# A change to a kernel

A Trainium2 kernel in raw Bass. Each change is traced through the code before it is run; then its result is given, and at the end why.

## The inputs

From the reference program:

~~~python
kernel_name = 'mk_vit_tower_cls_d2_tok_img512_r4_6244b1'
~~~

The reference program's inputs, by name, type and shape:

~~~text
x: float32 [32, 3, 64, 64]
cls_tok: float32 [1, 1, 128]
L0_tok_W: float32 [128, 768]
L0_tok_b: float32 [128]
L0_attn_wq: complex64 [8, 16, 16]
L0_attn_wk: complex64 [8, 16, 16]
L0_attn_wv: complex64 [8, 16, 16]
L0_attn_w1: complex64 [128, 128]
L0_attn_w2: complex64 [128, 128]
L0_attn_gn_scale: float32 [128]
L0_attn_gn_bias: float32 [128]
L0_ffn_gate_w: float32 [8, 128]
L0_ffn_gate_b: float32 [8]
L0_ffn_sw1: float32 [2, 512, 128]
L0_ffn_sb1: float32 [2, 512]
L0_ffn_sw2: float32 [2, 128, 512]
L0_ffn_sb2: float32 [2, 128]
L0_ffn_rw1: float32 [8, 512, 128]
L0_ffn_rb1: float32 [8, 512]
L0_ffn_rw2: float32 [8, 128, 512]
L0_ffn_rb2: float32 [8, 128]
L1_attn_w_qkv: float32 [128, 1536]
L1_attn_b_qkv: float32 [1536]
L1_attn_th1: float32 [8, 8]
L1_attn_th2: float32 [8, 8]
L1_attn_w_out: float32 [512, 128]
L1_attn_b_out: float32 [128]
L1_ffn_Wg: float32 [128, 32]
L1_ffn_W1: float32 [32, 128, 128]
L1_ffn_b1: float32 [32, 128]
L1_ffn_W2: float32 [32, 128, 128]
L1_ffn_b2: float32 [32, 128]
~~~

## The kernel

This version passes the check below. Parts that the changes do not touch are left out, as marked.

~~~python
from contextlib import ExitStack
import numpy as np
import concourse.bass as bass
from concourse import mybir
F32 = mybir.dt.float32
I32 = mybir.dt.int32
U32 = mybir.dt.uint32
F32R = mybir.dt.float32r
BF16 = mybir.dt.bfloat16
ALU = mybir.AluOpType
ACT = mybir.ActivationFunctionType
AX = mybir.AxisListType
B, S, D = 32, 17, 128
T = B * S
IMGS = 7
GT = IMGS * S
G = -(-T // GT)
KC = 6
H, E16 = 8, 16
EA, FF, FC = 10, 512, 4
NS = 2
ER = EA - NS
WR = 2 * ER + NS
DH = 64
HALF = T // 2
HC = 4
EM = 32
CAP = int(np.ceil(1.25 * 2 * T / EM))
SLOTS = CAP + CAP % 2
CHUNK = 8
QS = EM // CHUNK
# ... lines 32 to 39 stand in the diff
def rows(g):
    return min(GT, T - g * GT)
def cols(g):
    return slice(g * GT, g * GT + rows(g))
def build(nc, dram, out):
    with ExitStack() as ctx:
        def sb(name, shape, dt=F32):
            return ctx.enter_context(nc.sbuf_tensor(name, shape, dt))
        def sb_in(scope, name, shape, dt=F32):
            return scope.enter_context(nc.sbuf_tensor(name, shape, dt))
        def sem(name):
            return ctx.enter_context(nc.semaphore(name))
        ps = ctx.enter_context(nc.psum_tensor("ps", [128, 8, 512], F32))
        ident = sb("ident", [128, 128])
        gate_w = sb("gate_w", [128, ER])
        gate_b = sb("gate_b", [GT, ER])
        iota = sb("iota", [GT, EM])
        b1_cols = sb("b1_cols", [128, EA * FC])
        b2_rows = sb("b2_rows", [WR, D])
        one = sb("one", [128, 1])
        filler = sb("filler", [128, 512], BF16)
        minus_half = sb("minus_half", [GT, 1])
        ln_var = sb("ln_var", [GT, G])
        own_sel = sb("own_sel", [WR, ER])
# ... lines 64 to 67 left out
        th1 = sb("th1", [GT, H * H])
        th2 = sb("th2", [HC * S, 2, H])
        sel_m = sb("sel_m", [GT, S])
# ... lines 71 to 75 left out
        before = sb("before", [GT, GT], BF16)
# ... lines 77 to 86 left out
        xT = sb("xT", [128, T])
# ... lines 88 to 104 left out
        mix_w = sb("mix_w", [GT, H, H, S])
        mix2_w = sb("mix2_w", [HC * S, 2, H, S])
# ... lines 107 to 130 left out
        with ExitStack() as retention:
            patchesT = sb_in(retention, "patchesT", [128, KC, T])
            patch_w = sb_in(retention, "patch_w", [128, KC, D])
            w_proj = sb_in(retention, "w_proj", [128, 6, 128])
            w_vg = sb_in(retention, "w_vg", [128, 3 * D])
            w_ret_out = sb_in(retention, "w_ret_out", [128, D])
            gn_scale = sb_in(retention, "gn_scale", [GT, D])
# ... lines 138 to 157 stand in the diff
            embed_rows = sb_in(retention, "embed_rows", [2, D])
        with ExitStack() as hidden0:
            hid = sb_in(hidden0, "hid", [128, 2, FC, T])
            hid_hi = sb_in(hidden0, "hid_hi", [128, 2, FC, T], F32R)
            hid_lo = sb_in(hidden0, "hid_lo", [128, 2, FC, T], F32R)
            xT_hi = sb_in(hidden0, "xT_hi", [128, T], F32R)
            xT_lo = sb_in(hidden0, "xT_lo", [128, T], F32R)
# ... lines 165 to 176 left out
        disp = sb("disp", [GT, 2, G, CW], F32R)
        mhid = sb("mhid", [128, QS, CHUNK // 2, 3 * SLOTS])
# ... lines 179 to 185 stand in the diff
        loaded = {n: sem("ld_" + n) for n in small}
        w1_loaded = [sem(f"w1_loaded{s}") for s in range(2)]
        w2_loaded = [sem(f"w2_loaded{s}") for s in range(2)]
        patches_loaded = [sem(f"patches_loaded{c}") for c in range(KC)]
        zeroed = sem("zeroed")
# ... lines 191 to 196 left out
        aggr_ready = sem("aggr_ready")
        xn_turned = sem("xn_turned")
# ... lines 199 to 205 stand in the diff
        vg_out = sem("vg_out")
        s_done = sem("s_done")
# ... lines 208 to 224 stand in the diff
        ret_done = sem("ret_done")
        logits_done = sem("logits_done")
# ... lines 227 to 236 left out
        xT_hi_ready = sem("xT_hi_ready")
        xT_lo_ready = sem("xT_lo_ready")
# ... lines 239 to 249 left out
        mixw_ready = sem("mixw_ready")
# ... lines 251 to 269 left out
        h_joined = sem("h_joined")
# ... lines 271 to 296 left out
        def here(eng, *names):
            for n in names:
                eng.wait_ge(loaded[n], 16)
        def halves(ap):
            return ap.rearrange("p (a n) -> p a n", a=2)
        @blk.sync
        def _(sp):
            def load(name, dst, src):
                sp.dma_start(dst, src).then_inc(loaded[name], 16)
            load("patch_w", patch_w[:], dram["patch_w"])
            for c in range(KC):
                sp.dma_start(patchesT[:, c, :], dram["patchesT"][:, c, :]).then_inc(patches_loaded[c], 16)
            load("ident", ident[:], dram["ident"])
# ... lines 310 to 316 stand in the diff
            load("w_qkv", w_qkv[:], dram["w_qkv"])
            load("w_out", w_out[:], dram["w_out"])
            load("gate_w", gate_w[:], dram["gate_w"])
            load("gate_b", gate_b[:], dram["gate_b"].partition_broadcast(GT))
# ... lines 321 to 327 stand in the diff
            load("b_qk", b_qk[:], dram["b_qk"])
            load("b_v", b_v[:], dram["b_v"].partition_broadcast(GT))
            load("b_out", b_out[:], dram["b_out"].partition_broadcast(GT))
            load("block", block[:], dram["block"])
# ... lines 332 to 353 left out
        @blk.gpsimd
        def _(pool):
# ... lines 356 to 363 stand in the diff
            nc.gpsimd.memset(ones_r[:].bitcast(F32), 1.0)
            nc.gpsimd.memset(one[:], 1.0)
            nc.gpsimd.memset(minus_half[:], -0.5)
            nc.gpsimd.memset(w_rows[:].bitcast(F32), 1.0).then_inc(zeroed, 1)
            load("embed_rows", embed_rows[:], dram["embed_rows"])
            load("embed_ind", embed_ind[:], dram["embed_ind"])
# ... lines 370 to 377 stand in the diff
            pool.wait_ge(zeroed, 1)
            rstd(0)
# ... lines 380 to 387 stand in the diff
                    pool.wait_ge(up_done, e * FC - FC)
                nc.gpsimd.tensor_tensor(w1_hi[slot][:], w1_slot[slot][:], one[:].to_broadcast([128, FF]),
                                        ALU.mult).then_inc(w1_hi_ready, 1)
                pool.wait_ge(w1_hi_ready, e + 1)
                nc.gpsimd.tensor_tensor(w1_lo[slot][:], w1_slot[slot][:], w1_hi[slot][:].bitcast(F32),
                                        ALU.subtract).then_inc(w1_split, 1)
            def split_w2(e, slot, w_use, spent):
                pool.wait_ge(w2_loaded[slot], w_use)
                if spent is not None:
                    pool.wait_ge(down_done, spent)
                nc.gpsimd.tensor_tensor(w2_hi[slot][:], w2_slot[slot][:],
                                        one[:].unsqueeze(2).to_broadcast([128, FC, D]), ALU.mult).then_inc(w2_hi_ready, 1)
# ... lines 400 to 434 stand in the diff
                                        hid_hi[:, 0, 2 * p:2 * p + 2, :].bitcast(F32),
                                        ALU.subtract).then_inc(hid_lo0_ready, 1)
            split_w1(2, 0, 32, True)
            split_w1(3, 1, 32, True)
            split_w2(2, 0, 32, 2)
            with pool.Fori(0, (EA - 4) // 2) as k:
                split_w1(k * 2 + 4, 0, k * 16 + 48, True)
                split_w2(k * 2 + 3, 1, k * 16 + 32, k * 4 + 6)
# ... lines 443 to 448 stand in the diff
            nc.gpsimd.memset(buf[:, :, CW:], 0.0)
            nc.gpsimd.memset(mhid[:], 0.0).then_inc(gaps_zero, 1)
            pool.wait_ge(x_split, 1)
# ... lines 452 to 502 stand in the diff
                for c in range(FC):
                    act.wait_ge(up_done, e * FC + (c + 1))
                    if split is not None and c % 2 == 0:
                        act.wait_ge(split[0], split[1] + c // 2)
                    nc.scalar.activation(halves(hid[:, parity, c]), ps[:, 2 * (c % 2):2 * (c % 2) + 2, 0:HALF],
                                         ACT.Gelu, bias=b1_cols[:, bass.ds(e * FC + c, 1)]).then_inc(hid_ready, 1)
# ... lines 509 to 524 left out
            for u in range(8):
                act.wait_ge(qk_done, u + 1)
                dst = qT[:, u, :] if u < 4 else k1T[:, u - 4, :]
# ... lines 528 to 555 left out
            nc.scalar.copy(x_hi[:], xn[:]).then_inc(x_split, 1)
            act.wait_ge(shifted, 2)
            nc.scalar.activation(probs[:], probs[:], ACT.Exp).then_inc(exp_ready, 1)
            for g in range(G):
                act.wait_ge(w_turned, G + g + 1)
                nc.scalar.copy(slotT[:, cols(g)], ps[0:EM, 3 + g % 4, 0:rows(g)]).then_inc(wT_ready, 1)
            def gathered(q):
                act.wait_ge(gather_done, q + 1)
                nc.scalar.copy(buf[:, q % 2, 0:CW], ps[:, 0, 0:CW]).then_inc(buf_ready, 1)
            gathered(0)
            for g in range(G):
                act.wait_ge(w_turned, 2 * G + g + 1)
                nc.scalar.copy(weightT[0:EM, cols(g)], ps[0:EM, 3 + g % 4, 0:rows(g)]).then_inc(wT_ready, 1)
            here(act, "moe_b1")
            for q in range(QS):
# ... lines 571 to 582 left out
                nc.scalar.copy(o_hi[:, q], ps[0:PAIR, 3, :]).then_inc(mout_hi, 1)
            act.wait_ge(combined, QS)
            nc.scalar.copy(halves(yT[:]), ps[:, 6:8, 0:HALF]).then_inc(yT_ready, 1)
        @blk.vector
        def _(dve):
            steps = [0]
            def step(ins):
# ... lines 590 to 602 stand in the diff
            def aggregate(nth, g):
                dve.wait_ge(stats_ready, nth * G + g + 1)
                nc.vector.bn_aggr(mv[:, g, :], bn[:, g, :]).then_inc(aggr_ready, 1)
            def variance(nth, g):
                dve.wait_ge(aggr_ready, nth * G + g + 1)
                nc.vector.tensor_scalar(ln_var[:, g:g + 1], mv[:, g, 1:2], EPS, None,
                                        ALU.add).then_inc(var_ready, 1)
            def normalise(nth, g):
                dve.wait_ge(rstd_ready, nth * G + g + 1)
                nc.vector.tensor_scalar(xn[:, g, :], h[:, g, :], mv[:, g, 0:1], ln_rstd[:, g:g + 1],
                                        ALU.subtract, ALU.mult).then_inc(xn_ready, 1)
            def layernorm(nth, join):
                for t in range(G + 4):
                    if t < G:
                        join(t).then_inc(h_joined, 1)
                    for late, piece in ((1, stats), (2, aggregate), (3, variance), (4, normalise)):
                        if 0 <= t - late < G:
                            piece(nth, t - late)
            def top2(n_experts, nth):
# ... lines 622 to 624 left out
                nc.vector.tensor_tensor(p, p, r_max[:].unsqueeze(2).to_broadcast(shape),
                                        ALU.subtract).then_inc(shifted, 1)
                dve.wait_ge(exp_ready, nth)
# ... lines 628 to 642 left out
                ins = nc.vector.tensor_tensor(picked[:, :, 0:n_experts], picked[:, :, 0:n_experts],
                                              second[:, :, 0:n_experts], ALU.add)
                if nth == 2:
                    ins.then_inc(picked_ready, 1)
                    dve.wait_ge(picked_ready, 1)
# ... lines 648 to 729 stand in the diff
            nc.vector.tensor_tensor(probs[:, 0:G - 1, 0:ER],
                                    ps[0:GT, 4, 0:(G - 1) * ER].rearrange("p (g e) -> p g e", e=ER),
                                    gate_b[:].unsqueeze(1).to_broadcast([GT, G - 1, ER]), ALU.add)
# ... lines 733 to 737 left out
            nc.vector.tensor_tensor(w_rows[:, :, ER:2 * ER], weight[:, :, 0:ER],
                                    w_rows[:, :, 0:ER].bitcast(F32), ALU.subtract).then_inc(weight_ready, 1)
            def low(e, parity, p):
                dve.wait_ge(hid_hi_ready, e * 2 + (p + 1))
                nc.vector.tensor_tensor(hid_lo[:, parity, 2 * p:2 * p + 2, :], hid[:, parity, 2 * p:2 * p + 2, :],
                                        hid_hi[:, parity, 2 * p:2 * p + 2, :].bitcast(F32),
                                        ALU.subtract).then_inc(hid_lo_ready, 1)
            def spread_weights(first, last_):
                for x in range(first, last_):
                    dve.wait_ge(w_all_done, x + 1)
                    nc.vector.tensor_copy(halves(w_all[:, x, :]), ps[:, 6:8, 0:HALF]).then_inc(w_all_out, 1)
            def combine0(e, parity):
                for a in range(2):
                    half = slice(a * HALF, (a + 1) * HALF)
                    dve.wait_ge(down_done, e * 2 + (3 + a))
                    nc.vector.tensor_tensor(scaled[:, half], ps[:, 6 - 2 * parity + a, 0:HALF],
                                            w_all[:, bass.ds(e - NS, 1), half].rearrange("p a n -> p (a n)"),
                                            ALU.mult).then_inc(scaled_ready, 1)
                    dve.wait_ge(scaled_ready, e * 2 + (a - 3))
                    nc.vector.tensor_tensor(acc[:, half], acc[:, half], scaled[:, half],
                                            ALU.add).then_inc(down_used, 1)
            for g in range(G):
                dve.wait_ge(w_turned, g + 1)
                nc.vector.tensor_copy(w_rowsT[:, cols(g)], ps[0:WR, 4 + g % 4, 0:rows(g)]).then_inc(wT_ready, 1)
# ... lines 762 to 801 left out
            def mask_dots(g):
# ... lines 803 to 805 left out
                for p in range(2):
                    dve.wait_ge(dots_done, 2 * g + p + 1)
                    src = ps[0:n, p, 0:4 * GT].rearrange("p (c n) -> p c n", c=4)[:, :, 0:n]
# ... lines 809 to 816 left out
            for i in range(G + 3):
# ... lines 818 to 849 left out
                if 0 <= i - 1 < G:
# ... lines 851 to 855 left out
                    for p in range(2):
                        src = ps[0:m, 5, 0:H * S].rearrange("p (h m) -> p h m", h=H)[:, 4 * p:4 * p + 4]
# ... lines 858 to 973 left out
            for g in range(G):
                n = rows(g)
                dve.wait_ge(y_turned, g + 1)
                nc.vector.scalar_tensor_tensor(ymoe[0:n, g, :], ps[0:n, g, 0:D], kept[0:n, g:g + 1],
                                               h[0:n, g, :], ALU.mult, ALU.add).then_inc(result_ready, 1)
        @blk.tensor
        def _(pe):
            def mm(out_, lhsT, rhs, first=True, last=True):
                return nc.tensor.matmul(out_, lhsT, rhs, start=first, stop=last)
            def turn(ready, base, src, turned, evacuated, after=False, bank=5, banks=2, groups=range(G), between=None,
                     fill_bank=None):
                for g in groups:
                    n = rows(g)
                    pe.wait_ge(ready, base[g])
                    if g >= banks or after:
                        pe.wait_ge(evacuated[0], evacuated[1] + max(g + 1 - banks, 0))
                    nc.tensor.transpose(ps[0:src.shape[2], bank + g % banks, 0:n], src[0:n, g, :],
                                        ident[0:n, 0:n]).then_inc(turned, 1)
                    if between is not None and g >= 1:
                        between(g - 1)
                    if fill_bank is not None and g < G - 1:
                        fill(2, fill_bank)
            def turn_tokens(layer, groups=range(G), between=None):
                turn(xn_ready, [layer * G + g + 1 for g in range(G)], xn, xn_turned, (xT_ready, layer * G),
                     bank=TURN_BANK[layer], banks=2, groups=groups, between=between, fill_bank=FILL_BANK[layer])
            def fill(count, bank):
                for _ in range(count):
                    mm(ps[:, bank, :], filler[:, 0:128], filler[:])
# ... lines 1002 to 1010 left out
            for g in range(G):
                n = rows(g)
                mm(ps[0:n, g, 0:D], patchesT[:, KC - 1, cols(g)], patch_w[:, KC - 1, :], False, False)
                mm(ps[0:n, g, 0:D], embed_ind[:, 0:n], embed_rows[:], False, True).then_inc(embed_done, 1)
# ... lines 1015 to 1091 stand in the diff
                        pe.wait_ge(w1_split, e + 1)
                    if not (peeled_first and c < 2):
                        pe.wait_ge(hid_ready, e * FC + (c - 1))
                    parts = ((w1_hi, xT_hi), (w1_lo, xT_hi), (w1_hi, xT_lo))
                    for i, (w, x) in enumerate(parts):
                        if peeled_first and c == 0 and i == 2:
                            pe.wait_ge(xT_lo_ready, G)
# ... lines 1099 to 1385 left out
            for g in range(G):
                nc.tensor.transpose(ps[0:rows(g), g, 0:D], yT[:, cols(g)], ident[:]).then_inc(y_turned, 1)
def lay_out(i):
# ... lines 1389 to 1404 left out
    for hh in range(H):
# ... lines 1406 to 1417 left out
    gammas = (1.0 - np.exp(np.linspace(np.log(1.0 / 512.0), np.log(1.0 / 32.0), H))).astype(f)
    at = np.arange(GT)
    same = at[:, None] // S == at[None, :] // S
# ... lines 1421 to 1426 stand in the diff
    w1 = np.concatenate([i["L0_ffn_sw1"], i["L0_ffn_rw1"]])
    w2 = np.concatenate([i["L0_ffn_sw2"], i["L0_ffn_rw2"]])
# ... lines 1429 to 1462 left out
    dram = {k: nc.dram_tensor("in_" + k, v.shape, mybir.dt.from_np(v.dtype), kind="ExternalInput").ap()
            for k, v in arrays.items()}
# ... lines 1465 to 1468 left out
~~~

## The check

Each version is built for the chip and then run in the instruction-level simulator with its race detector on. The run must end, and the outputs must be finite and agree with the reference within bounds. A version can fail by a data race, a semaphore race, a deadlock, NaN or inf, wrong values, a read of memory that it has not written, or a refusal by the build. The simulator fills memory that was never written with NaN and refuses most reads of bytes that still belong to an earlier tile.

## Change 1, to the kernel above

~~~diff
--- before.py
+++ after.py
@@ -32,8 +32,9 @@
 CW = CHUNK * SLOTS
 PAIR = 2 * SLOTS
 FAR = 64
-TURN_BANK = (5, 5, 5, 0)
-FILL_BANK = (7, 7, 7, 2)
+TURN_BANK = (5, 0, 5, 0)
+FILL_BANK = (7, None, 7, 2)
+VG_BANKS = (5, 6, 7, 5, 6)
 RSQRT_SEED = 0x5F3759DF
 V_BANKS = (4, 7, 3, 6)
 EPS = 1e-5
@@ -138,20 +139,19 @@
             gn_bias = sb_in(retention, "gn_bias", [GT, D])
             decay = sb_in(retention, "decay", [GT, 4, 2, GT])
             kT = sb_in(retention, "kT", [128, 2, T])
-            q_own = sb_in(retention, "q_own", [128, 4, 4, T])
+            qT0 = sb_in(retention, "qT0", [128, 2, 2, T])
+            centre_w = sb_in(retention, "centre_w", [128, D // 2])
+            sq = sb_in(retention, "sq", [GT, 2, H, E16 + 1])
             vg = sb_in(retention, "vg", [GT, G, 3 * D])
             sd = sb_in(retention, "sd", [GT, 2, 4, 2, 2, GT])
-            y = sb_in(retention, "y", [GT, G, D])
-            yc = sb_in(retention, "yc", [GT, G, D])
+            z = sb_in(retention, "z", [GT, G, D])
+            gate_t = sb_in(retention, "gate_t", [GT, G, D])
             gate = sb_in(retention, "gate", [GT, G, D])
             gate_s = sb_in(retention, "gate_s", [GT, G, D])
             gate_o = sb_in(retention, "gate_o", [GT, G, D])
             yT_raw = sb_in(retention, "yT_raw", [128, 2, 2, GT])
-            gn_bn = sb_in(retention, "gn_bn", [GT, G * H, 6])
-            gn_mv = sb_in(retention, "gn_mv", [GT, G * H, 2])
             gn_var = sb_in(retention, "gn_var", [GT, G * H])
             gn_rstd = sb_in(retention, "gn_rstd", [GT, G * H])
-            gn_tmp = sb_in(retention, "gn_tmp", [GT, G * H])
             zT = sb_in(retention, "zT", [128, T])
             sign = sb_in(retention, "sign", [128, 1])
             embed_ind = sb_in(retention, "embed_ind", [2, GT])
@@ -179,7 +179,7 @@
         o_hi = sb("o_hi", [PAIR, QS, 4 * D], F32R)
         o_lo = sb("o_lo", [PAIR, QS, 4 * D], F32R)
         small = ["patch_w", "embed_ind", "embed_rows", "ident", "w_proj", "w_vg", "w_ret_out",
-                 "gn_scale", "gn_bias", "sign", "decay", "gate_w", "gate_b", "iota", "b1_cols", "b2_rows", "own_sel",
+                 "gn_scale", "gn_bias", "sign", "decay", "centre_w", "gate_w", "gate_b", "iota", "b1_cols", "b2_rows", "own_sel",
                  "w_qkv", "b_qk", "b_v", "th1", "th2", "sel_m", "w_out", "b_out", "block",
                  "block_scaled", "router_w", "before", "ones", "moe_b1", "moe_b2",
                  "slot_row", "slot_col", "pair_sel", "own_row", "m1", "m2"]
@@ -199,7 +199,6 @@
         xT_ready = sem("xT_ready")
         proj_done = sem("proj_done")
         proj_out = sem("proj_out")
-        q_zeroed = sem("q_zeroed")
         filler_ready = sem("filler_ready")
         q_out = sem("q_out")
         vg_done = sem("vg_done")
@@ -208,17 +207,16 @@
         s_out = sem("s_out")
         y_done = sem("y_done")
         yT_out = sem("yT_out")
-        yh_turned = sem("yh_turned")
-        gn_mean_ready = sem("gn_mean_ready")
-        centred = sem("centred")
-        gn_step = sem("gn_step")
-        gated = sem("gated")
-        y_out = sem("y_out")
-        gexp_ready = sem("gexp_ready")
-        gexp1_ready = sem("gexp1_ready")
-        grecip_ready = sem("grecip_ready")
-        pool_step = sem("pool_step")
+        gate_step = sem("gate_step")
+        gn_halved = sem("gn_halved")
         gates_ready = sem("gates_ready")
+        tanh_ready = sem("tanh_ready")
+        yc_done = sem("yc_done")
+        sq_ready = sem("sq_ready")
+        gvar_ready = sem("gvar_ready")
+        grstd_ready = sem("grstd_ready")
+        yc_gated = sem("yc_gated")
+        z_scaled = sem("z_scaled")
         z_ready = sem("z_ready")
         z_turned = sem("z_turned")
         zT_ready = sem("zT_ready")
@@ -310,7 +308,9 @@
             load("w_proj", w_proj[:], dram["w_proj"])
             load("w_vg", w_vg[:], dram["w_vg"])
             load("decay", decay[:], dram["decay"])
+            load("centre_w", centre_w[:], dram["centre_w"])
             load("w_ret_out", w_ret_out[:], dram["w_ret_out"])
+            load("own_sel", own_sel[:], dram["own_sel"])
             for s in range(2):
                 sp.dma_start(w1_slot[s][:], dram["w1"][:, s, :]).then_inc(w1_loaded[s], 16)
                 sp.dma_start(w2_slot[s][:], dram["w2"][:, s]).then_inc(w2_loaded[s], 16)
@@ -321,7 +321,6 @@
             load("iota", iota[:], dram["iota"])
             load("b1_cols", b1_cols[:], dram["b1_cols"])
             load("b2_rows", b2_rows[:], dram["b2_rows"])
-            load("own_sel", own_sel[:], dram["own_sel"])
             load("th1", th1[:], dram["th1"].partition_broadcast(GT))
             load("th2", th2[:], dram["th2"])
             load("sel_m", sel_m[:], dram["sel_m"])
@@ -356,8 +355,7 @@
             def load(name, dst, src):
                 pool.dma_start(dst, src).then_inc(loaded[name], 16)
             nc.gpsimd.memset(h[:, G - 1, :], 0.0)
-            nc.gpsimd.memset(vg[:, G - 1, :], 0.0)
-            nc.gpsimd.memset(y[:, G - 1, :], 0.0)
+            nc.gpsimd.memset(sq[:, :, :, E16:E16 + 1], EPS)
             nc.gpsimd.memset(probs[:], 0.0)
             nc.gpsimd.memset(slots[:], 0.0)
             nc.gpsimd.memset(second[:], 0.0)
@@ -370,8 +368,8 @@
             load("sign", sign[:], dram["sign"])
             load("gn_scale", gn_scale[:], dram["gn_scale"].partition_broadcast(GT))
             load("gn_bias", gn_bias[:], dram["gn_bias"].partition_broadcast(GT))
-            def rstd(nth):
-                for g in range(G):
+            def rstd(nth, groups=range(G)):
+                for g in groups:
                     pool.wait_ge(var_ready, nth * G + g + 1)
                     nc.gpsimd.tensor_tensor(ln_rstd[:, g:g + 1], ln_var[:, g:g + 1], minus_half[:],
                                             ALU.pow).then_inc(rstd_ready, 1)
@@ -380,8 +378,6 @@
             load("pair_sel", pair_sel[:], dram["pair_sel"])
             load("before", before[:], dram["before"])
             load("ones", ones[:], dram["ones"])
-            pool.wait_ge(gexp_ready, 1)
-            nc.gpsimd.tensor_scalar(gate[:], gate[:], 1.0, None, ALU.add).then_inc(gexp1_ready, 1)
             def split_w1(e, slot, w_use, reuse):
                 pool.wait_ge(w1_loaded[slot], w_use)
                 if reuse:
@@ -400,35 +396,47 @@
                 pool.wait_ge(w2_hi_ready, e + 1)
                 nc.gpsimd.tensor_tensor(w2_lo[slot][:], w2_slot[slot][:], w2_hi[slot][:].bitcast(F32),
                                         ALU.subtract).then_inc(w2_split, 1)
-            for e in range(2):
-                split_w1(e, e, 16, False)
-                split_w2(e, e, 16, None)
+            def gates(g):
+                n = rows(g)
+                pool.wait_ge(tanh_ready, g + 1)
+                swish = vg[0:n, g, 2 * D:3 * D]
+                nc.gpsimd.tensor_tensor(gate[0:n, g, :], gate_t[0:n, g, :], swish, ALU.mult).then_inc(gate_step, 1)
+                pool.wait_ge(gate_step, 2 * g + 1)
+                nc.gpsimd.tensor_tensor(gate[0:n, g, :], gate[0:n, g, :], swish, ALU.add).then_inc(gate_step, 1)
+                pool.wait_ge(gate_step, 2 * g + 2)
+                nc.gpsimd.tensor_tensor(gate_s[0:n, g, :], gate[0:n, g, :], gn_scale[0:n, :],
+                                        ALU.mult).then_inc(gates_ready, 1)
+                nc.gpsimd.tensor_tensor(gate_o[0:n, g, :], gate[0:n, g, :], gn_bias[0:n, :],
+                                        ALU.mult).then_inc(gates_ready, 1)
+            def head_rstd(g):
+                n = rows(g)
+                pool.wait_ge(gvar_ready, g + 1)
+                own = slice(g * H, (g + 1) * H)
+                nc.gpsimd.tensor_tensor(gn_rstd[0:n, own], gn_var[0:n, own], minus_half[0:n].to_broadcast([n, H]),
+                                        ALU.pow).then_inc(grstd_ready, 1)
+            split_w1(0, 0, 16, False)
             here(pool, "own_sel")
             nc.gpsimd.tensor_copy(pick_row[:], own_sel[:].unsqueeze(2).to_broadcast([WR, ER, 128])
                                   ).then_inc(pick_ready, 1)
-            pool.wait_ge(grecip_ready, G)
-            nc.gpsimd.tensor_tensor(gate[:], gate[:], vg[:, :, 2 * D:3 * D], ALU.mult).then_inc(pool_step, 1)
-            pool.wait_ge(pool_step, 1)
             here(pool, "gn_scale", "gn_bias")
-            nc.gpsimd.tensor_tensor(gate_s[:], gate[:], gn_scale[:].unsqueeze(1).to_broadcast([GT, G, D]),
-                                    ALU.mult).then_inc(gates_ready, 1)
-            nc.gpsimd.tensor_tensor(gate_o[:], gate[:], gn_bias[:].unsqueeze(1).to_broadcast([GT, G, D]),
-                                    ALU.mult).then_inc(gates_ready, 1)
-            here(pool, "th1", "th2", "sel_m")
-            nc.gpsimd.tensor_tensor(mix_w[:].rearrange("p h g m -> p (h g) m"),
-                                    th1[:].unsqueeze(2).to_broadcast([GT, H * H, S]),
-                                    sel_m[:].unsqueeze(1).to_broadcast([GT, H * H, S]),
-                                    ALU.mult).then_inc(mixw_ready, 1)
-            nc.gpsimd.tensor_tensor(mix2_w[:].rearrange("p c h m -> p (c h) m"),
-                                    th2[:].rearrange("p c h -> p (c h)").unsqueeze(2).to_broadcast([HC * S, 2 * H, S]),
-                                    sel_m[0:HC * S].unsqueeze(1).to_broadcast([HC * S, 2 * H, S]),
-                                    ALU.mult).then_inc(mixw_ready, 1)
-            pool.wait_ge(gn_mean_ready, 1)
-            nc.gpsimd.tensor_tensor(yc[:].rearrange("p g (h e) -> p (g h) e", h=H),
-                                    y[:].rearrange("p g (h e) -> p (g h) e", h=H),
-                                    gn_mv[:, :, 0:1].to_broadcast([GT, G * H, E16]),
-                                    ALU.subtract).then_inc(centred, 1)
-            rstd(1)
+            nc.gpsimd.tensor_scalar(gn_scale[:], gn_scale[:], 0.5, None, ALU.mult).then_inc(gn_halved, 1)
+            nc.gpsimd.tensor_scalar(gn_bias[:], gn_bias[:], 0.5, None, ALU.mult).then_inc(gn_halved, 1)
+            pool.wait_ge(gn_halved, 2)
+            gates(0)
+            gates(1)
+            gates(2)
+            head_rstd(0)
+            gates(3)
+            gates(4)
+            head_rstd(1)
+            split_w2(0, 0, 16, None)
+            head_rstd(2)
+            split_w1(1, 1, 16, False)
+            head_rstd(3)
+            rstd(1, range(0, 1))
+            head_rstd(4)
+            rstd(1, range(1, G))
+            split_w2(1, 1, 16, None)
             for p in range(2):
                 pool.wait_ge(hid_hi_ready, p + 1)
                 nc.gpsimd.tensor_tensor(hid_lo[:, 0, 2 * p:2 * p + 2, :], hid[:, 0, 2 * p:2 * p + 2, :],
@@ -443,6 +451,15 @@
                 split_w1(k * 2 + 5, 1, k * 16 + 48, True)
                 split_w2(k * 2 + 4, 0, k * 16 + 48, k * 4 + 8)
             split_w2(EA - 1, 1, 16 * (EA // 2), 2 * (EA - 1))
+            here(pool, "th1", "th2", "sel_m")
+            nc.gpsimd.tensor_tensor(mix_w[:].rearrange("p h g m -> p (h g) m"),
+                                    th1[:].unsqueeze(2).to_broadcast([GT, H * H, S]),
+                                    sel_m[:].unsqueeze(1).to_broadcast([GT, H * H, S]),
+                                    ALU.mult).then_inc(mixw_ready, 1)
+            nc.gpsimd.tensor_tensor(mix2_w[:].rearrange("p c h m -> p (c h) m"),
+                                    th2[:].rearrange("p c h -> p (c h)").unsqueeze(2).to_broadcast([HC * S, 2 * H, S]),
+                                    sel_m[0:HC * S].unsqueeze(1).to_broadcast([HC * S, 2 * H, S]),
+                                    ALU.mult).then_inc(mixw_ready, 1)
             rstd(2)
             rstd(3)
             pool.wait_ge(xn_ready, 4 * G)
@@ -452,51 +469,57 @@
             nc.gpsimd.tensor_tensor(x_lo[:], xn[:], x_hi[:].bitcast(F32), ALU.subtract).then_inc(x_split, 1)
         @blk.scalar
         def _(act):
-            def turn_out(layer):
-                for g in range(G):
+            def turn_out(layer, groups=range(G)):
+                for g in groups:
                     act.wait_ge(xn_turned, layer * G + g + 1)
                     nc.scalar.copy(xT[:, cols(g)], ps[:, TURN_BANK[layer] + g % 2, 0:rows(g)]).then_inc(xT_ready, 1)
             turn_out(0)
             here(act, "sign")
-            for u in range(6):
-                kind, j = u // 2, u % 2
+            for u in (0, 2, 4):
                 act.wait_ge(proj_done, u + 1)
-                if kind == 0:
-                    last = nc.scalar.copy(halves(kT[:, j, :]), ps[:, 2 * (u % 2):2 * (u % 2) + 2, 0:HALF])
+                src = ps[:, 0:2, 0:HALF]
+                if u == 0:
+                    last = nc.scalar.copy(halves(kT[:, 0, :]), src)
+                elif u == 2:
+                    last = nc.scalar.activation(halves(qT0[:, 0, 0, :]), src, ACT.Copy, scale=sign[:, 0:1])
                 else:
-                    act.wait_ge(q_zeroed, 1)
-                    for r in range(2):
-                        own = slice(32 * r, 32 * r + 32)
-                        dst = halves(q_own[own, r, 2 * j + kind - 1, :])
-                        src = ps[own, 2 * (u % 2):2 * (u % 2) + 2, 0:HALF]
-                        if kind == 1:
-                            last = nc.scalar.activation(dst, src, ACT.Copy, scale=sign[own, 0:1])
-                        else:
-                            last = nc.scalar.mul(dst, src, -1.0)
+                    last = nc.scalar.mul(halves(qT0[:, 0, 1, :]), src, -1.0)
                 last.then_inc(proj_out, 1)
-            act.wait_ge(zeroed, 1)
-            for g in range(G):
+            def values_out0(g):
+                n = rows(g)
                 act.wait_ge(vg_done, g + 1)
-                nc.scalar.copy(vg[0:rows(g), g, :], ps[0:rows(g), 4 + g % 4, 0:3 * D]).then_inc(vg_out, 1)
-            act.wait_ge(vg_out, G)
-            nc.scalar.activation(gate[:], vg[:, :, 2 * D:3 * D], ACT.Exp, scale=-1.0).then_inc(gexp_ready, 1)
-            for g in range(G + 1):
-                if g < G:
-                    act.wait_ge(y_done, g + 1)
-                    nc.scalar.copy(yT_raw[:, g % 2, :, 0:rows(g)],
-                                   ps[:, 4 + g % 2, 0:2 * GT].rearrange("p (j n) -> p j n", j=2)[:, :, 0:rows(g)]
-                                   ).then_inc(yT_out, 1)
-                if g >= 1:
-                    f, n = g - 1, rows(g - 1)
-                    act.wait_ge(yh_turned, f + 1)
-                    nc.scalar.copy(
-                        y[0:n, f, :].rearrange("p (j r e) -> p j r e", j=2, r=4),
-                        ps[0:n, 6 + f % 2, 0:256].rearrange("p (j r e) -> p j r e", j=2, r=4)[:, :, :, 0:E16]
-                    ).then_inc(y_out, 1)
-            for g in range(G):
+                nc.scalar.copy(vg[0:n, g, :], ps[0:n, VG_BANKS[g], 0:3 * D]).then_inc(vg_out, 1)
+                nc.scalar.activation(gate_t[0:n, g, :], ps[0:n, VG_BANKS[g], 2 * D:3 * D], ACT.Tanh,
+                                     scale=0.5).then_inc(tanh_ready, 1)
+            def heads_out(g):
+                if g >= 2:
+                    act.wait_ge(yc_done, g - 1)
+                act.wait_ge(y_done, g + 1)
+                nc.scalar.copy(yT_raw[:, g % 2, :, 0:rows(g)],
+                               ps[:, 4, 0:2 * GT].rearrange("p (j n) -> p j n", j=2)[:, :, 0:rows(g)]
+                               ).then_inc(yT_out, 1)
+            def squares(g):
+                n = rows(g)
+                act.wait_ge(yc_done, g + 1)
+                nc.scalar.activation(sq[0:n, g % 2, :, 0:E16], ps[0:n, 5, 0:D].rearrange("p (h e) -> p h e", h=H), ACT.Square,
+                                     scale=E16 ** -0.5).then_inc(sq_ready, 1)
+            def z_out(g):
                 act.wait_ge(z_turned, g + 1)
-                nc.scalar.copy(zT[:, cols(g)], ps[:, 5 + g % 2, 0:rows(g)]).then_inc(zT_ready, 1)
-            turn_out(1)
+                nc.scalar.copy(zT[:, cols(g)], ps[:, 6, 0:rows(g)]).then_inc(zT_ready, 1)
+            values_out0(0)
+            values_out0(1)
+            values_out0(2)
+            for i in range(1, G + 6):
+                if i <= 2:
+                    values_out0(i + 2)
+                if i - 1 < G:
+                    heads_out(i - 1)
+                if 0 <= i - 4 < G:
+                    z_out(i - 4)
+                if 0 <= i - 2 < G:
+                    squares(i - 2)
+                if 0 <= i - 6 < G:
+                    turn_out(1, range(i - 6, i - 5))
             act.wait_ge(shifted, 1)
             nc.scalar.activation(probs[:, :, 0:ER], probs[:, :, 0:ER], ACT.Exp).then_inc(exp_ready, 1)
             def gelus(e, parity, split=None, spent=None):
@@ -590,13 +613,6 @@
                 steps[0] += 1
                 ins.then_inc(dve_step, 1)
                 dve.wait_ge(dve_step, steps[0])
-            def rsqrt(out_, var, tmp):
-                step(nc.vector.tensor_scalar(out_.bitcast(I32), var.bitcast(I32), -0.5, float(RSQRT_SEED),
-                                             ALU.mult, ALU.add))
-                for _ in range(3):
-                    step(nc.vector.tensor_tensor(tmp, out_, out_, ALU.mult))
-                    step(nc.vector.scalar_tensor_tensor(tmp, tmp, -0.5, var, ALU.mult, ALU.mult))
-                    step(nc.vector.scalar_tensor_tensor(out_, tmp, 1.5, out_, ALU.add, ALU.mult))
             def stats(nth, g):
                 dve.wait_ge(h_joined, nth * G + g + 1)
                 nc.vector.bn_stats(bn[:, g, :], h[:, g, :]).then_inc(stats_ready, 1)
@@ -648,82 +664,91 @@
                 else:
                     step(ins)
             nc.vector.memset(filler[:], 1.0).then_inc(filler_ready, 1)
-            nc.vector.memset(q_own[:], 0.0).then_inc(q_zeroed, 1)
             dve.wait_ge(zeroed, 1)
             def embedded(g):
                 dve.wait_ge(embed_done, g + 1)
                 return nc.vector.tensor_copy(h[0:rows(g), g, :], ps[0:rows(g), g, 0:D])
             layernorm(0, embedded)
             here(dve, "decay", "sign")
-            dve.wait_ge(q_zeroed, 1)
-            for u in range(2, 6):
-                kind, j = u // 2, u % 2
+            for u in (1, 3, 5):
                 dve.wait_ge(proj_done, u + 1)
-                for r in range(2, 4):
-                    own = slice(32 * r, 32 * r + 32)
-                    last = nc.vector.tensor_scalar(halves(q_own[own, r, 2 * j + kind - 1, :]),
-                                                   ps[own, 2 * (u % 2):2 * (u % 2) + 2, 0:HALF],
-                                                   sign[own, 0:1] if kind == 1 else -1.0, None, ALU.mult)
+                src = ps[:, 2:4, 0:HALF]
+                if u == 1:
+                    last = nc.vector.tensor_copy(halves(kT[:, 1, :]), src)
+                elif u == 3:
+                    last = nc.vector.tensor_scalar(halves(qT0[:, 1, 0, :]), src, sign[:, 0:1], None, ALU.mult)
+                else:
+                    last = nc.vector.tensor_scalar(halves(qT0[:, 1, 1, :]), src, -1.0, None, ALU.mult)
                 last.then_inc(q_out, 1)
-            def head_stats(g):
-                dve.wait_ge(y_out, g + 1)
-                for hh in range(H):
-                    nc.vector.bn_stats(gn_bn[:, g * H + hh, :], y[:, g, hh * E16:(hh + 1) * E16]).then_inc(gn_step, 1)
-            for g in range(G):
+            def decayed(g):
                 n = rows(g)
                 if g >= 2:
                     dve.wait_ge(y_done, g - 1)
-                for j in range(2):
-                    for a in range(2):
-                        dve.wait_ge(s_done, 4 * g + 2 * j + a + 1)
-                        src = ps[0:n, 2 * j + a, 0:4 * GT].rearrange("p (r n) -> p r n", r=4)[:, :, 0:n]
-                        nc.vector.tensor_tensor(sd[0:n, g % 2, :, j, a, 0:n], src, decay[0:n, :, j, 0:n],
-                                                ALU.mult).then_inc(s_out, 1)
-                for f in ((), (0,), (1, 2), (3, 4), ())[g]:
-                    dve.wait_ge(gexp1_ready, 1)
-                    nc.vector.reciprocal(gate[:, f, :], gate[:, f, :]).then_inc(grecip_ready, 1)
-                if g >= 3:
-                    head_stats(g - 3)
-            def head_means(g):
-                dve.wait_ge(gn_step, H * (g + 1))
-                for hh in range(g * H, g * H + H):
-                    last = nc.vector.bn_aggr(gn_mv[:, hh, :], gn_bn[:, hh, :])
-                return last
-            for g in range(G - 3, G):
-                head_means(g - 2)
-                head_stats(g)
-            head_means(G - 2)
-            last = head_means(G - 1)
-            last.then_inc(gn_mean_ready, 1)
-            dve.wait_ge(gn_mean_ready, 1)
-            step(nc.vector.tensor_scalar(gn_var[:], gn_mv[:, :, 1], EPS, None, ALU.add))
-            rsqrt(gn_rstd[:], gn_var[:], gn_tmp[:])
-            dve.wait_ge(gates_ready, 2)
-            step(nc.vector.tensor_tensor(gate_s[:].rearrange("p g (h e) -> p (g h) e", h=H),
-                                         gate_s[:].rearrange("p g (h e) -> p (g h) e", h=H),
-                                         gn_rstd[:].unsqueeze(2).to_broadcast([GT, G * H, E16]), ALU.mult))
-            dve.wait_ge(centred, 1)
-            for g in range(G + 1):
-                if g < G:
-                    nc.vector.tensor_tensor(yc[:, g, :], yc[:, g, :], gate_s[:, g, :], ALU.mult).then_inc(gated, 1)
-                if g >= 1:
-                    dve.wait_ge(gated, g)
-                    nc.vector.tensor_tensor(yc[:, g - 1, :], yc[:, g - 1, :], gate_o[:, g - 1, :],
-                                            ALU.add).then_inc(z_ready, 1)
+                for r in range(4):
+                    dve.wait_ge(s_done, 4 * g + r + 1)
+                    src = ps[0:n, r, 0:4 * GT].rearrange("p (j a n) -> p j a n", j=2, a=2)[:, :, :, 0:n]
+                    nc.vector.tensor_tensor(sd[0:n, g % 2, r, :, :, 0:n], src,
+                                            decay[0:n, r, :, 0:n].unsqueeze(2).to_broadcast([n, 2, 2, n]),
+                                            ALU.mult).then_inc(s_out, 1)
+            def heads(ap):
+                return ap.rearrange("p (h e) -> p h e", h=H)
+            def head_var(g):
+                n = rows(g)
+                dve.wait_ge(sq_ready, g + 1)
+                nc.vector.tensor_reduce(gn_var[0:n, g * H:(g + 1) * H], sq[0:n, g % 2], AX.X,
+                                        ALU.add).then_inc(gvar_ready, 1)
+            def gate_heads(g):
+                n = rows(g)
+                dve.wait_ge(gates_ready, 2 * g + 2)
+                nc.vector.tensor_tensor(z[0:n, g, :], ps[0:n, 5, 0:D], gate_s[0:n, g, :],
+                                        ALU.mult).then_inc(yc_gated, 1)
+            def scale_heads(g):
+                n = rows(g)
+                dve.wait_ge(yc_gated, g + 1)
+                dve.wait_ge(grstd_ready, g + 1)
+                nc.vector.tensor_tensor(heads(z[0:n, g, :]), heads(z[0:n, g, :]),
+                                        gn_rstd[0:n, g * H:(g + 1) * H].unsqueeze(2).to_broadcast([n, H, E16]),
+                                        ALU.mult).then_inc(z_scaled, 1)
+            def offset_heads(g):
+                n = rows(g)
+                dve.wait_ge(z_scaled, g + 1)
+                nc.vector.tensor_tensor(z[0:n, g, :], z[0:n, g, :], gate_o[0:n, g, :], ALU.add).then_inc(z_ready, 1)
             def retained(g):
                 n = rows(g)
                 dve.wait_ge(ret_done, g + 1)
-                return nc.vector.tensor_tensor(h[0:n, g, :], ps[0:n, g, 0:D], h[0:n, g, :], ALU.add)
-            layernorm(1, retained)
-            for g in range(G + 1):
-                if g < G:
-                    dve.wait_ge(xT_ready, G + g + 1)
-                    nc.vector.tensor_copy(xT_hi[:, cols(g)], xT[:, cols(g)]).then_inc(xT_hi_ready, 1)
-                if g >= 1:
-                    own = cols(g - 1)
-                    dve.wait_ge(xT_hi_ready, g)
-                    nc.vector.tensor_tensor(xT_lo[:, own], xT[:, own], xT_hi[:, own].bitcast(F32),
-                                            ALU.subtract).then_inc(xT_lo_ready, 1)
+                nc.vector.tensor_tensor(h[0:n, g, :], ps[0:n, 7, 0:D], h[0:n, g, :], ALU.add).then_inc(h_joined, 1)
+            def token_hi(g):
+                dve.wait_ge(xT_ready, G + g + 1)
+                nc.vector.tensor_copy(xT_hi[:, cols(g)], xT[:, cols(g)]).then_inc(xT_hi_ready, 1)
+            def token_lo(g):
+                own = cols(g)
+                dve.wait_ge(xT_hi_ready, g + 1)
+                nc.vector.tensor_tensor(xT_lo[:, own], xT[:, own], xT_hi[:, own].bitcast(F32),
+                                        ALU.subtract).then_inc(xT_lo_ready, 1)
+            for i in range(G + 8):
+                if i < G:
+                    decayed(i)
+                if 0 <= i - 3 < G:
+                    scale_heads(i - 3)
+                if 0 <= i - 2 < G:
+                    head_var(i - 2)
+                if 0 <= i - 3 < G:
+                    offset_heads(i - 3)
+                if 0 <= i - 2 < G:
+                    gate_heads(i - 2)
+                if 0 <= i - 5 < G:
+                    normalise(1, i - 5)
+                if 0 <= i - 4 < G:
+                    retained(i - 4)
+                if 0 <= i - 7 < G:
+                    token_lo(i - 7)
+                if 0 <= i - 4 < G:
+                    stats(1, i - 4)
+                if 0 <= i - 6 < G:
+                    token_hi(i - 6)
+                if 0 <= i - 4 < G:
+                    aggregate(1, i - 4)
+                    variance(1, i - 4)
             n = rows(G - 1)
             here(dve, "gate_b", "iota")
             dve.wait_ge(logits_done, G)
@@ -1015,77 +1040,99 @@
             here(pe, "ident")
             fill(4, 7)
             turn_tokens(0)
-            here(pe, "w_proj", "w_vg")
+            here(pe, "w_proj")
             pe.wait_ge(xT_ready, G)
             for u in range(6):
                 if u >= 2:
-                    pe.wait_ge(proj_out, u - 1)
-                if u >= 4:
-                    pe.wait_ge(q_out, u - 3)
+                    pe.wait_ge(q_out if u % 2 else proj_out, u // 2)
                 for a in range(2):
                     last = mm(ps[:, 2 * (u % 2) + a, 0:HALF], w_proj[:, u, :], xT[:, a * HALF:(a + 1) * HALF])
                 last.then_inc(proj_done, 1)
-            for g in range(G):
-                if g >= 4:
-                    pe.wait_ge(vg_out, g - 3)
-                mm(ps[0:rows(g), 4 + g % 4, 0:3 * D], xT[:, cols(g)], w_vg[:]).then_inc(vg_done, 1)
+            here(pe, "w_vg")
+            def values_gates(g):
+                if g >= 3:
+                    pe.wait_ge(tanh_ready, g - 2)
+                mm(ps[0:rows(g), VG_BANKS[g], 0:3 * D], xT[:, cols(g)], w_vg[:]).then_inc(vg_done, 1)
             def scores(g):
                 n = rows(g)
-                for j in range(2):
-                    for a in range(2):
-                        u = 4 * g + 2 * j + a
-                        if u >= 4:
-                            pe.wait_ge(s_out, u - 3)
-                        dst = ps[0:n, 2 * j + a, 0:4 * GT].rearrange("p (r n) -> p r n", r=4)[:, :, 0:n]
-                        mm(dst, kT[:, j, cols(g)], q_own[:, :, 2 * j + a, cols(g)]).then_inc(s_done, 1)
+                for r in range(4):
+                    own = slice(32 * r, 32 * r + 32)
+                    if g >= 1:
+                        pe.wait_ge(s_out, 4 * (g - 1) + r + 1)
+                    for j in range(2):
+                        dst = ps[0:n, r, 0:4 * GT].rearrange("p (j a n) -> p j a n", j=2, a=2)[:, j, :, 0:n]
+                        last = mm(dst, kT[own, j, cols(g)], qT0[own, j, :, cols(g)])
+                    last.then_inc(s_done, 1)
             def retain(g):
                 n = rows(g)
+                pe.wait_ge(vg_out, g + 1)
                 pe.wait_ge(s_out, 4 * g + 4)
-                if g >= 2:
-                    pe.wait_ge(yT_out, g - 1)
+                if g >= 1:
+                    pe.wait_ge(yT_out, g)
                 for j in range(2):
                     for a in range(2):
                         for r in range(4):
                             at = a * D + (4 * j + r) * E16
-                            last = mm(ps[32 * r:32 * r + 32, 4 + g % 2, j * GT:j * GT + n],
+                            last = mm(ps[32 * r:32 * r + 32, 4, j * GT:j * GT + n],
                                       vg[0:n, g, at:at + 32], sd[0:n, g % 2, r, j, a, 0:n], a == 0, a == 1)
                 last.then_inc(y_done, 1)
-            def turn_heads(g):
+            def centre(g):
                 n = rows(g)
                 pe.wait_ge(yT_out, g + 1)
-                if g >= 2:
-                    pe.wait_ge(y_out, g - 1)
+                if g == 0:
+                    here(pe, "centre_w")
+                    pe.wait_ge(tanh_ready, 4)
+                else:
+                    pe.wait_ge(yc_gated, g)
                 for j in range(2):
-                    last = nc.tensor.transpose(ps[0:n, 6 + g % 2, j * D:(j + 1) * D], yT_raw[:, g % 2, j, 0:n],
-                                               ident[:])
-                last.then_inc(yh_turned, 1)
-            pe.wait_ge(proj_out, 6)
-            pe.wait_ge(q_out, 4)
-            scores(0)
-            pe.wait_ge(vg_out, G)
-            for g in range(1, G):
-                scores(g)
-                retain(g - 1)
-                if g >= 2:
-                    turn_heads(g - 2)
-            retain(G - 1)
-            turn_heads(G - 2)
-            turn_heads(G - 1)
-            fill(32, 3)
-            turn(z_ready, [g + 1 for g in range(G)], yc, z_turned, (zT_ready, 0))
-            here(pe, "w_ret_out")
-            for g in range(G):
+                    last = mm(ps[0:n, 5, j * (D // 2):(j + 1) * (D // 2)], yT_raw[:, g % 2, j, 0:n], centre_w[:])
+                last.then_inc(yc_done, 1)
+            def turn_z(g):
+                n = rows(g)
+                pe.wait_ge(z_ready, g + 1)
+                if g == 0:
+                    pe.wait_ge(tanh_ready, G)
+                else:
+                    pe.wait_ge(zT_ready, g)
+                nc.tensor.transpose(ps[0:D, 6, 0:n], z[0:n, g, :], ident[0:n, 0:n]).then_inc(z_turned, 1)
+            def retention_out(g):
                 n = rows(g)
                 pe.wait_ge(zT_ready, g + 1)
-                mm(ps[0:n, g, 0:D], zT[:, cols(g)], w_ret_out[:]).then_inc(ret_done, 1)
+                if g == 0:
+                    here(pe, "w_ret_out")
+                else:
+                    pe.wait_ge(h_joined, G + g)
+                mm(ps[0:n, 7, 0:D], zT[:, cols(g)], w_ret_out[:]).then_inc(ret_done, 1)
             def logits(layer, g, bank, w):
                 n_e = w.shape[1]
                 pe.wait_ge(xT_ready, layer * G + g + 1)
                 mm(ps[0:rows(g), bank, g * n_e:(g + 1) * n_e], xT[:, cols(g)], w[:]).then_inc(logits_done, 1)
-            here(pe, "gate_w")
-            fill(7, 7)
-            turn_tokens(1, between=lambda g: logits(1, g, 4, gate_w))
-            logits(1, G - 1, 4, gate_w)
+            values_gates(0)
+            pe.wait_ge(proj_out, 3)
+            pe.wait_ge(q_out, 3)
+            scores(0)
+            values_gates(1)
+            values_gates(2)
+            for i in range(1, G + 7):
+                if i < G:
+                    scores(i)
+                if i <= 2:
+                    values_gates(i + 2)
+                if i - 1 < G:
+                    retain(i - 1)
+                if 0 <= i - 4 < G:
+                    turn_z(i - 4)
+                if 0 <= i - 2 < G:
+                    centre(i - 2)
+                if 0 <= i - 4 < G:
+                    retention_out(i - 4)
+                if i == 6:
+                    here(pe, "gate_w")
+                    pe.wait_ge(s_out, 4 * G)
+                if 0 <= i - 6 < G:
+                    turn_tokens(1, range(i - 6, i - 5))
+                if 0 <= i - 7 < G:
+                    logits(1, i - 7, 4, gate_w)
             def up(e, slot, peeled_first=False, after_chunk=None, chunks=range(FC)):
                 for c in chunks:
                     if c == 0:
@@ -1421,6 +1468,10 @@
     late = at[None, :] - at[:, None]
     dec = [np.where(same & (late >= 0), g.astype(np.float64) ** np.maximum(late, 0), 0.0) for g in gammas]
     a["decay"] = np.stack(dec).astype(f).reshape(2, 4, GT, GT).transpose(2, 1, 0, 3)
+    centre = np.zeros((4, 2, E16, 4, E16), f)
+    for r in range(4):
+        centre[r, 0, :, r] = np.eye(E16, dtype=f) - f(1.0 / E16)
+    a["centre_w"] = centre.reshape(128, D // 2)
     a["gate_w"] = i["L0_ffn_gate_w"].T
     a["gate_b"] = i["L0_ffn_gate_b"]
     a["iota"] = np.broadcast_to(np.arange(EM, dtype=f), (GT, EM))
~~~

### Trace

1. The diff in order.
- Constants: `TURN_BANK[1]` 5→0, `FILL_BANK[1]` None, new `VG_BANKS`.
- SBUF: `q_own`, `y`, `yc`, `gn_bn`, `gn_mv`, `gn_tmp` go; `qT0`, `centre_w`, `sq`, `z`, `gate_t` come.
- Semaphores: eleven go; nine and `ld_centre_w` come.
- SP: `centre_w` load added, `own_sel` moved earlier.
- Pool: `sq` memset to EPS; `rstd` takes groups; per-group `gates` and `head_rstd`; split order changed; the `mix_w` work moves after the expert loop.
- ACT: even projections, tanh, `heads_out`, `squares`, `z_out`, pipelined `turn_out(1)`.
- DVE: odd projections, a 13-trip pipeline.
- PE: row-tiled scores, centring matmul, an 11-trip pipeline.
- Host: the `centre_w` array.

2. Sizes: GT=119, G=5, last group 68 rows, HALF=272. `q_own` freed 34816 bytes per partition, while `qT0` takes 8704 and the other additions a few KiB. Space shrinks.

3. Projections. u=0,2,4 use banks 0-1 and ACT; u=1,3,5 use banks 2-3 and DVE. PE waits `q_out if u % 2 else proj_out, u // 2`: u=2 needs `proj_out` 1 (u=0 evacuated), u=5 needs `q_out` 2 (u=1 and u=3 evacuated). `scores(0)` follows both counts at 3. The layout matches: u=2,3 give a=0 with sign and u=4,5 give a=1 with -1.

4. Scores. Is K=32 at partition 32r legal, and do row tiles share a bank? The Trainium skill gives 0/32/64/96 as tile starts and forbids different row tiles in one bank. `ps[0:n, r, ...]` gives row tile r its own bank. Both j matmuls in it are the same row tile with disjoint columns, each complete in itself, so a second start flag harms nothing. Shapes: rhs [32,2,n], dst [n,2,n]. The old zero padding of `q_own` selected the same 32 rows, so the values match. Reuse waits `s_out` 4(g-1)+r+1, the evacuation of that bank.

5. `decayed`: src [n,2,2,n], decay [n,2,n] broadcast over a, output `sd[.., r, j, a, n]`; `retain` reads the same indices. For g=2 the wait `y_done` 1 means slot 0 was consumed.

6. Values: banks 5,6,7,5,6. Group 3 waits `tanh_ready` 1, group 4 waits 2. The copy out of the same bank precedes tanh on ACT, a strict FIFO queue. Layer-0 turn banks 5,6 were emptied at `xT_ready` G. `centre(0)` takes bank 5 after `tanh_ready` 4, `turn_z(0)` bank 6 after 5, and `retention_out(0)` bank 7 later on PE. Each reuse has its wait.

7. Bank 5 has two readers. ACT `squares(g)` waits `yc_done`; `gate_heads(g)` lacks a direct `yc_done` wait. Is it ordered? In the same trip `head_var(g)` runs first and waits `sq_ready` g+1, which follows the centring and the ACT read. `centre(g)` then waits `yc_gated` g. No two engines meet on the bank.

8. Two-slot buffers. `heads_out(2)` waits `yc_done` 1 before overwriting `yT_raw` slot 0. `squares(2)` overwrites `sq` slot 0; its `yc_done` 3 needs `yc_gated` 2, later on DVE than `head_var(0)`. The EPS column is written before `zeroed`, on which DVE waits. Bank 4: `retain(g)` waits `yT_out` g.

9. Arithmetic. `centre_w` holds I-1/16 in rows 0-15 of each 32-row block and zeros below, so the extra 16 finite rows vanish. Squares scaled by 1/4 sum to the variance, plus EPS. (tanh(x/2)+1)x times the halved affine is x·sigmoid(x) times the affine. Halving is awaited by `gn_halved` 2. z = yc·gate_s·rstd + gate_o agrees with the old form.

10. Is there a deadlock? First trips: PE i=1 does scores 1, values 3, retain 0; i=2 does scores 2, values 4, retain 1, centre 0. ACT i=1 does values 3, heads 0; i=2 values 4, heads 1, squares 0. DVE i=2 does decayed 2, head_var 0, gate_heads 0. PE i=3 `centre(1)` needs `yc_gated` 1, from DVE i=2.
Middle: PE i=4 `turn_z(0)` needs `offset_heads(0)`, DVE i=3, needing `grstd_ready` 1; Pool reaches it after gates 0-2. `scores(4)` needs decayed 3, already issued in DVE i=3 ahead of scale 0. `retention_out(0)` needs ACT `z_out(0)`, behind heads 3, which needs `retain(3)`, earlier on PE. All met.

11. DVE i=5: scale 2 needs `head_rstd(2)`, behind only `split_w2(0)` and its load. `normalise(1,0)` needs Pool's `rstd(1, range(0, 1))`, behind `head_rstd(3)`, whose `head_var(3)` precedes in the same trip. DVE i=6: normalise 1 needs `head_rstd(4)` first, and `head_var(4)` is earlier in that trip. DVE's `retained(2)` needs PE i=6, which needs zT 3 and `h_joined` 7, from i=5. Last trips: PE turns group 4 at i=10 and its logits run at i=11; ACT ends at i=10; DVE `token_lo(4)` at i=11. Counts close.

12. `turn_tokens(1)` uses banks 0,1 after `s_out` 20; group 2 waits `xT_ready` 6. The following `up` also writes banks 0,1, but `logits(1, 4)` waits `xT_ready` 10 first. Bank 4 logits follow `centre(4)`, whose `yT_out` 5 ends bank 4's earlier use.

13. Scope overlap: `hidden0` reuses retention bytes, and `token_hi(0)` now runs inside the pipeline. Adding printed sizes, `xT_hi` begins at 3×17408=52224 and `xT_lo` ends at 56576. Retention: `patchesT` 13056, through `decay` 26080, `kT` 30432, `qT0` 39136, `centre_w` 39392, `sq` 40480, `vg` 48160, `sd` to 63392. Both land inside `sd`, with kilobytes of margin. Could `retain(4)` still read `sd`? `token_hi(0)` waits `xT_ready` 6, which needs ACT's copy of the PE turn issued in trip 6, after `retain(4)` in trip 5; the skill states MATMULs complete in program order. DVE's own `sd` writes were consumed by that retain. The region is free.

14. Later `hid` writes follow `up`, after every PE trip. The other `hidden0` tensors are left out.

15. `xT` overwrite by `turn_out(1)`: ACT has waited `vg_done` 5, behind all projection reads. `xn`, `mv` and `ln_rstd` reuse is ordered through `proj_done` and `var_ready`. The moved `mix_w` work sits before `rstd(2)`, with its loads awaited.

16. Partial last group: all new reads use 0:n, so dropping the memsets of `vg` and `y` leaves no unwritten read; `h` keeps its memset.

17. No fault remains in the printed lines. The riskiest access is the early `xT_hi` write over `sd`, closed by `dve.wait_ge(xT_ready, G + g + 1)`. Next is the row-tiled score matmul, closed by one bank per r. The forecast is a pass.

Verdict before the run: it passes the check (chance of passing: 83 in 100).

### Result

The version passed the check. It also gave the right result on a Trainium2 chip.

## Why change 1 passed

A near version failed with a data race:

~~~text
PsumBankConflict: PSUM bank conflict (core 0): DVE READ(ps) and the earlier PE WRITE(ps) both use PSUM bank 4, partitions 0-31, and nothing orders them: the earlier instruction is PE instruction #226 and engine DVE is only synchronized with PE instructions through #225.
Prior Instruction I-1962 :  PE Matmult wait:S[xT_ready]>=10 out=[dt.float32@ps_set+2080:[[4096, 68], [1, 8]]] in=[dt.float32@gate_w_set:[[8, 128], [1, 8]], dt.float32@xT_set+476:[[544, 128], [1, 68]]] start_tensor_calc=True stop_tensor_calc=True tile_size=(128, 128) tile_position=(0, 0)  update:S[logits_done]++1
[cut]
~~~

From that version to this one:

~~~diff
--- before.py
+++ after.py
@@ -1134,5 +1134,4 @@
                 if 0 <= i - 7 < G:
                     logits(1, i - 7, 4, gate_w)
-            logits(1, G - 1, 4, gate_w)
             def up(e, slot, peeled_first=False, after_chunk=None, chunks=range(FC)):
                 for c in chunks:
~~~

The place where the near version broke was the hand-over of bank 4 from the gate logits to DVE. The loop `for i in range(1, G + 7):` runs i = 1 to 11, and `if 0 <= i - 7 < G:` issues `logits(1, i - 7, 4, gate_w)` for groups 0 to 4. That is five increments of `logits_done`, exactly what `dve.wait_ge(logits_done, G)` counts before DVE reads bank 4.

The change removes the old line `logits(1, G - 1, 4, gate_w)` that followed `turn_tokens(1, ...)`. The near version still had it after the loop. The message's output offset 2080 is 2048 + 32: bank 4, columns from 32, which is group 4 with 8 experts. Its `xT_set+476` is 4 × 119, group 4 again. The loop has already issued group 4, so this is a sixth logits matmul into bank 4. DVE's wait is met at five, so its read is synchronized only through PE #225, and nothing orders it against #226.

The rule is the message's own: two engines on one PSUM bank and the same partitions must be ordered. The Trainium skill's PSUM page says the same of bank and quadrant, and that hardware raises an error instead of stalling. The near version on a chip: not run.

The trace in hindsight. The forecast was right. Steps 11 and 12 came nearest: "its logits run at i=11" places the last logits in the loop, and step 12 clears bank 4's earlier use. Neither counts five `logits_done` increments against `dve.wait_ge(logits_done, G)`, the hand-over the near version broke.

Step 11 is false in "behind only `split_w2(0)` and its load": on Pool, `head_rstd(2)` also stands behind `gates(3)`, `gates(4)` and `head_rstd(1)`, and it waits `gvar_ready` 3. None of these blocks it for ever.

The passing run and the correct chip result settle the row-tiled scores, the hang question and the `xT_hi` writes over `sd`. Step 14 rested on left-out lines for the other `hidden0` tensors.

To carry over. When a per-group call moves into a pipelined loop, check that no tail call after the loop repeats the last group, and that its increments equal the reader's wait before another engine reads that PSUM bank.
